# Repacking the high and low float32r parts of q and k for the causal score matmuls, with the copies, DMAs and semaphores that feed them

A Trainium2 kernel in raw Bass, reviewed for correctness before it was run.

## The reference

~~~python
import numpy as np
import jax
import jax.numpy as jnp
def _softmax(x, axis=-1):
    return jax.nn.softmax(x, axis=axis)
def _gelu(x):
    return jax.nn.gelu(x, approximate=True)
def _silu(x):
    return jax.nn.silu(x)
def _sigmoid(x):
    return jax.nn.sigmoid(x)
def _layernorm(x, axis=-1, eps=1e-05):
    m = jnp.mean(x, axis=axis, keepdims=True)
    v = jnp.var(x, axis=axis, keepdims=True)
    return (x - m) / jnp.sqrt(v + eps)
def _scatter_add(tgt, idx, src, axis=0):
    return tgt.at[idx].add(src)
def _segment_sum(src, seg, n):
    return jax.ops.segment_sum(src, seg, n)
kernel_name = 'mk_seq_preln_d1_jaxref_r2_430cbf'
def setup_inputs(seed: int=0):
    np.random.seed(seed)
    _w = jnp.asarray
    def _L0_attn_setup():
        import jax, jax.numpy as jnp
        import numpy as np
        B, T, D, H = (4, 1024, 512, 16)
        HD = D // H
        EPS = 1e-06
        def _phi(x):
            return jax.nn.elu(x) + 1.0
        def _linear_attn(x, Wq, bq, Wk, bk, Wv, bv, Wo, bo):
            b, t, d = x.shape
            def proj(W, bias):
                y = x @ W.T + bias
                return y.reshape(b, t, H, HD).transpose(0, 2, 1, 3)
            qp = _phi(proj(Wq, bq))
            kp = _phi(proj(Wk, bk))
            v = proj(Wv, bv)
            q_tm = qp.transpose(2, 0, 1, 3)
            k_tm = kp.transpose(2, 0, 1, 3)
            v_tm = v.transpose(2, 0, 1, 3)
            kv0 = jnp.zeros((b, H, HD, HD), dtype=x.dtype)
            ks0 = jnp.zeros((b, H, HD), dtype=x.dtype)
            def step(carry, inp):
                kv, ksum = carry
                kt, vt, qt = inp
                kv = kv + jnp.einsum('bhd,bhe->bhde', kt, vt)
                ksum = ksum + kt
                num = jnp.einsum('bhd,bhde->bhe', qt, kv)
                den = jnp.einsum('bhd,bhd->bh', qt, ksum)[..., None] + EPS
                return ((kv, ksum), num / den)
            _, out_tm = jax.lax.scan(step, (kv0, ks0), (k_tm, v_tm, q_tm))
            out = out_tm.transpose(1, 0, 2, 3).reshape(b, t, d)
            return out @ Wo.T + bo
        key = jax.random.key(seed)
        ks = jax.random.split(key, 9)
        s = 1.0 / np.sqrt(D)
        return {'x': jax.random.normal(ks[0], (B, T, D), dtype=jnp.float32), 'Wq': jax.random.normal(ks[1], (D, D), dtype=jnp.float32) * s, 'bq': jnp.zeros((D,), dtype=jnp.float32), 'Wk': jax.random.normal(ks[2], (D, D), dtype=jnp.float32) * s, 'bk': jnp.zeros((D,), dtype=jnp.float32), 'Wv': jax.random.normal(ks[3], (D, D), dtype=jnp.float32) * s, 'bv': jnp.zeros((D,), dtype=jnp.float32), 'Wo': jax.random.normal(ks[4], (D, D), dtype=jnp.float32) * s, 'bo': jnp.zeros((D,), dtype=jnp.float32)}
    _L0_attn_in = _L0_attn_setup()
    def _L0_ffn_setup():
        import jax, jax.numpy as jnp
        import numpy as np
        CAPACITY_FACTOR = 1.25
        key = jax.random.key(seed)
        ks = jax.random.split(key, 6)
        B, S, H, E = (4, 2048, 512, 8)
        scale = 1.0 / np.sqrt(H)
        return {'tokens': jax.random.normal(ks[0], (B, S, H), dtype=jnp.float32), 'gate_w': jax.random.normal(ks[1], (E, H), dtype=jnp.float32) * scale, 'w1': jax.random.normal(ks[2], (E, H, H), dtype=jnp.float32) * scale, 'b1': jax.random.normal(ks[3], (E, H), dtype=jnp.float32) * 0.01, 'w2': jax.random.normal(ks[4], (E, H, H), dtype=jnp.float32) * scale, 'b2': jax.random.normal(ks[5], (E, H), dtype=jnp.float32) * 0.01}
    _L0_ffn_in = _L0_ffn_setup()
    _d = {'L0_attn_x': _L0_attn_in['x'], 'L0_attn_Wq': _L0_attn_in['Wq'], 'L0_attn_bq': _L0_attn_in['bq'], 'L0_attn_Wk': _L0_attn_in['Wk'], 'L0_attn_bk': _L0_attn_in['bk'], 'L0_attn_Wv': _L0_attn_in['Wv'], 'L0_attn_bv': _L0_attn_in['bv'], 'L0_attn_Wo': _L0_attn_in['Wo'], 'L0_attn_bo': _L0_attn_in['bo'], 'L0_ffn_gate_w': _L0_ffn_in['gate_w'], 'L0_ffn_w1': _L0_ffn_in['w1'], 'L0_ffn_b1': _L0_ffn_in['b1'], 'L0_ffn_w2': _L0_ffn_in['w2'], 'L0_ffn_b2': _L0_ffn_in['b2']}
    _x0 = _d['L0_attn_x']
    _d['L0_attn_x'] = jax.random.normal(jax.random.fold_in(jax.random.key(seed), 1), (16, 1024, 512), dtype=_x0.dtype)
    del _x0
    return _d
def reference(L0_attn_x, L0_attn_Wq, L0_attn_bq, L0_attn_Wk, L0_attn_bk, L0_attn_Wv, L0_attn_bv, L0_attn_Wo, L0_attn_bo, L0_ffn_gate_w, L0_ffn_w1, L0_ffn_b1, L0_ffn_w2, L0_ffn_b2):
    def _L0_attn_ref(x, Wq, bq, Wk, bk, Wv, bv, Wo, bo):
        import jax, jax.numpy as jnp
        import numpy as np
        B, T, D, H = (4, 1024, 512, 16)
        HD = D // H
        EPS = 1e-06
        def _phi(x):
            return jax.nn.elu(x) + 1.0
        def _linear_attn(x, Wq, bq, Wk, bk, Wv, bv, Wo, bo):
            b, t, d = x.shape
            def proj(W, bias):
                y = x @ W.T + bias
                return y.reshape(b, t, H, HD).transpose(0, 2, 1, 3)
            qp = _phi(proj(Wq, bq))
            kp = _phi(proj(Wk, bk))
            v = proj(Wv, bv)
            q_tm = qp.transpose(2, 0, 1, 3)
            k_tm = kp.transpose(2, 0, 1, 3)
            v_tm = v.transpose(2, 0, 1, 3)
            kv0 = jnp.zeros((b, H, HD, HD), dtype=x.dtype)
            ks0 = jnp.zeros((b, H, HD), dtype=x.dtype)
            def step(carry, inp):
                kv, ksum = carry
                kt, vt, qt = inp
                kv = kv + jnp.einsum('bhd,bhe->bhde', kt, vt)
                ksum = ksum + kt
                num = jnp.einsum('bhd,bhde->bhe', qt, kv)
                den = jnp.einsum('bhd,bhd->bh', qt, ksum)[..., None] + EPS
                return ((kv, ksum), num / den)
            _, out_tm = jax.lax.scan(step, (kv0, ks0), (k_tm, v_tm, q_tm))
            out = out_tm.transpose(1, 0, 2, 3).reshape(b, t, d)
            return out @ Wo.T + bo
        return _linear_attn(x, Wq, bq, Wk, bk, Wv, bv, Wo, bo)
    def _L0_ffn_ref(tokens, gate_w, w1, b1, w2, b2):
        import jax, jax.numpy as jnp
        import numpy as np
        CAPACITY_FACTOR = 1.25
        B, S, H = tokens.shape
        E = gate_w.shape[0]
        N = B * S
        cap = int(CAPACITY_FACTOR * N / E)
        x = tokens.reshape(N, H)
        probs = jax.nn.softmax(x @ gate_w.T, axis=-1)
        top2_w, top2_idx = jax.lax.top_k(probs, 2)
        a_e = top2_idx.reshape(-1)
        a_w = top2_w.reshape(-1)
        tok_id = jnp.arange(2 * N) // 2
        counts = jnp.bincount(a_e, length=E)
        keep = counts <= cap
        valid = keep[a_e]
        onehot = jax.nn.one_hot(a_e, E, dtype=jnp.int32)
        pos = jnp.take_along_axis(jnp.cumsum(onehot, axis=0) - 1, a_e[:, None], axis=1)[:, 0]
        p = jnp.where(valid, jnp.minimum(pos, cap - 1), cap)
        x_a = x[tok_id]
        buf = jnp.zeros((E, cap + 1, H), dtype=x.dtype).at[a_e, p].set(x_a)
        h = jax.nn.silu(jnp.einsum('ech,efh->ecf', buf, w1) + b1[:, None, :])
        y = jnp.einsum('ecf,egf->ecg', h, w2) + b2[:, None, :]
        contrib = y[a_e, p] * (a_w * valid.astype(x.dtype))[:, None]
        out = contrib.reshape(N, 2, H).sum(axis=1)
        return out.reshape(B, S, H)
    x = L0_attn_x
    x = x + _L0_attn_ref(_layernorm(x, axis=-1), L0_attn_Wq, L0_attn_bq, L0_attn_Wk, L0_attn_bk, L0_attn_Wv, L0_attn_bv, L0_attn_Wo, L0_attn_bo)
    x = x + _L0_ffn_ref(_layernorm(x, axis=-1), L0_ffn_gate_w, L0_ffn_w1, L0_ffn_b1, L0_ffn_w2, L0_ffn_b2)
    return x
_drawn_inputs = setup_inputs
def setup_inputs(seed=0):
    import zlib
    import numpy as np
    out = dict(_drawn_inputs(seed))
    spreads = {'L0_attn_bq': (0.0, 0.8),
     'L0_attn_bk': (0.0, 0.8),
     'L0_attn_bv': (0.0, 0.1),
     'L0_attn_bo': (0.0, 0.1)}
    factors = {'L0_attn_Wq': 8.0, 'L0_attn_Wk': 4.611}
    for name, (base, spread) in spreads.items():
        noise = np.random.default_rng([zlib.crc32(name.encode()), seed]).standard_normal(out[name].shape)
        drawn = base * np.exp(spread * noise) if base else spread * noise
        out[name] = jnp.asarray(drawn.astype(out[name].dtype))
    for name, factor in factors.items():
        out[name] = (out[name] * factor).astype(out[name].dtype)
    return out
~~~

## The kernel before

This version passed the check below.

Parts that the change does not touch are left out, as marked.

~~~python
from contextlib import ExitStack
import numpy as np
import concourse.bass as bass
import concourse.mybir as mybir
F32 = mybir.dt.float32
F32R = mybir.dt.float32r
I32 = mybir.dt.int32
ALU = mybir.AluOpType
ACT = mybir.ActivationFunctionType
AXX = mybir.AxisListType.X
P = 128
HEADS, HD = 16, 32
D = HEADS * HD
KD = D // P
HPG = P // HD
TPB = 4
BT = TPB * P
E = 8
EH = E // 2
DH = D // 2
HW = DH + EH
LN_EPS = 1e-5
DEN_EPS = 1e-6
CAPACITY_FACTOR = 1.25
CREDIT = 2
NBANK = 4
CHUNKS = {(0, 0): [("Q", 0)], (0, 1): [("K", 0)], (0, 2): [("Q", 1)],
# ... lines 28 to 46 left out
USES = ring_uses()
BANK = {u: n % NBANK for n, u in enumerate(USES)}
def part_of(kind):
    return "attn" if kind in ("T", "O") else "turn" if kind == "X" else "proj"
def uses_of(parts):
    return [u for u in USES if part_of(u[0]) in parts]
def per_bank(parts):
    return [sum(BANK[u] == k for u in uses_of(parts)) for k in range(NBANK)]
ALL = ("attn", "proj", "turn")
class Step:
    def __init__(self, i, off, parts, base):
        self.i, self.off, self.parts, self.base = i, off, parts, base
    def has(self, part):
        return part in self.parts
    def lin(self, k, off, c=0):
        return self.i * (2 * k) + (k * off + c)
    def before(self, k):
        return self.base[k] if isinstance(self.i, int) else self.i * (2 * per_bank(ALL)[k]) + self.base[k]
    def use(self, u):
        k = BANK[u]
        rank = sum(BANK[v] == k for v in uses_of(self.parts)[:uses_of(self.parts).index(u)])
        n = self.base[k] + rank
        if isinstance(self.i, int):
# ... lines 70 to 74 left out
def choosing(dve, z, order, count, shape, scratch, done, before, exp_wait):
# ... lines 76 to 83 left out
    def pick(values, out):
        return [lambda: dve.tensor_reduce(top, values, AXX, ALU.max),
                lambda: dve.tensor_tensor(eq, values, top_wide, ALU.is_equal),
                lambda: dve.tensor_tensor(key, eq, order_wide, ALU.mult),
                lambda: dve.tensor_reduce(top, key, AXX, ALU.max),
                lambda: dve.tensor_tensor(out, key, top_wide, ALU.is_equal)]
    def sums():
        exp_wait()
        return dve.tensor_reduce(top, z, AXX, ALU.add)
    steps = [lambda: dve.tensor_reduce(top, z, AXX, ALU.max),
             lambda: dve.tensor_tensor(z, z, top_wide, ALU.subtract),
             sums,
             lambda: dve.reciprocal(top, top),
             lambda: dve.tensor_tensor(z, z, top_wide, ALU.mult),
             *pick(z, picked),
             lambda: dve.tensor_scalar(left, picked, -2.0, None, ALU.mult),
             lambda: dve.tensor_tensor(left, left, z, ALU.add),
             *pick(left, eq),
             lambda: dve.tensor_tensor(picked, picked, eq, ALU.add),
             lambda: dve.tensor_tensor(z, z, picked, ALU.mult),
             lambda: dve.tensor_reduce(count, picked.rearrange("p t e -> p e t"), AXX, ALU.add)]
    assert len(steps) == CHOOSE_STEPS
    return [lambda s=s: link(s()) for s in steps]
CHOOSE_STEPS, SHIFTED = 20, 2
def attention(nc, ctx, io, n_blocks, keepers, capacity):
# ... lines 109 to 111 left out
    def sb(name, shape, dt=F32):
        return ctx.enter_context(nc.sbuf_tensor(name, shape, dt))[:]
    def ps(name, shape):
        return ctx.enter_context(nc.psum_tensor(name, shape, F32))[:]
    def sem(name, credit=0):
        return Sem(ctx.enter_context(nc.semaphore(name)), credit)
    w_q = [sb(f"wq_{h}", [P, KD, D], F32R) for h in ("hi", "lo")]
    w_k = [sb(f"wk_{h}", [P, KD, D], F32R) for h in ("hi", "lo")]
    w_v = [sb(f"wv_{h}", [P, KD, 2, HW], F32R) for h in ("hi", "lo")]
    w_o = [sb(f"wo_{h}", [P, KD, 2, HW], F32R) for h in ("hi", "lo")]
    x_in = sb("x_in", [P, TPB, D])
    x_norm = sb("x_norm", [P, 2, D])
    xt = [sb(f"xt_{h}", [P, KD, BT], F32R) for h in ("hi", "lo")]
    q_raw = sb("q_raw", [P, KD, BT])
    q_div = sb("q_div", [P, KD, BT])
    q_hl = sb("q_hl", [P, KD, 2, P], F32R)
    k_hl = sb("k_hl", [P, KD, 2, P], F32R)
    q_diag = sb("q_diag", [P, KD, 2, HPG, P], F32R)
    k_t = sb("k_t", [P, 2, KD, BT])
    k_sum = sb("k_sum", [P, KD, BT])
    k_carry = sb("k_carry", [P, KD])
    e_tmp = sb("e_tmp", [P, 2, BT])
    v_tok = sb("v_tok", [P, TPB, D])
    k_tok = sb("k_tok", [P, D])
    s_mask = sb("s_mask", [P, 2, HPG, P])
    kv_diag = sb("kv_diag", [P, KD, P])
    o_t = [sb(f"o_{h}", [P, KD, P], F32R) for h in ("hi", "lo")]
    res = sb("res", [P, 2, D])
    den = sb("den", [P, BT])
    rden_high = sb("rden_high", [P, BT], F32R)
    rden = sb("rden", [P, BT], F32R)
    lo_rows = sb("lo_rows", [P, 1])
    causal = sb("causal", [P, P])
    diag_blocks = sb("diag_blocks", [P, P])
    head_cols = sb("head_cols", [P, HD])
    spread = sb("spread", [P, KD, P], F32R)
    bias = sb("bias", [P, 2, KD])
# ... lines 149 to 172 left out
    ring = ps("ring", [P, NBANK, 512])
    s_ps = ps("s_ps", [P, 2, HPG, P])
    num_ps = ps("num_ps", [P, KD, P])
    kv_ps = ps("kv_ps", [P, KD, P])
# ... lines 177 to 179 left out
    def repeat(ap, n):
        return ap.unsqueeze(1).to_broadcast([ap.shape[0], n, ap.shape[1]])
    stages = {"wq_t": q_raw, "wk_t": k_t[:, 0], "wv_t": v_tok, "wo_t": k_t[:, 1], "wo": q_div}
    split_of = {"wq_t": w_q, "wk_t": w_k, "wv_t": w_v, "wo_t": w_o}
    SPLITS = list(split_of)
    spread_f = s_mask[:, 0]
    low = s_mask[:, 1, 0, 0:KD * HPG].rearrange("p (g j) -> p g j", g=KD)
    w_load = {name: sem(f"load_{name}") for name in stages}
    ready = {name: sem(f"ready_{name}") for name in SPLITS}
# ... lines 189 to 192 left out
    COLS, ROWS, BIASES, CONSTS = 4 * 16, 2 * 16, 3, 16 + E
    READY = {"wq_t": 1, "wk_t": 1, "wv_t": 2, "wo_t": 4}
# ... lines 195 to 214 left out
    def split_high(act, name):
        act.wait_ge(w_load[name].handle, 16)
        stage, parts = weights(name)
        act.activation(parts[0], stage, ACT.Copy).then_inc(high_split.handle, 1)
    def split_low(dve, name):
        dve.wait_ge(high_split.handle, SPLITS.index(name) + 1)
        stage, parts = weights(name)
        dve.tensor_tensor(parts[1], stage, parts[0].bitcast(F32), ALU.subtract).then_inc(ready[name].handle, 1)
    def split_gates(dve, name, gates, n):
        w = split_of[name]
# ... lines 225 to 246 left out
    def sum_gates(pe):
# ... lines 248 to 250 left out
        for k in range(KD):
            for f in range(KD):
                pe.matmul(num_ps[:, 0, k * E:(k + 1) * E], stages["wo"][:, f, k * P:(k + 1) * P],
                          gw[:, f, :], start=f == 0, stop=f == KD - 1)
        for m, g in enumerate((gw, gw_bo)):
            for f in range(KD):
                mm = pe.matmul(kv_ps[:, 0, m * E:(m + 1) * E], ones, g[:, f, :],
                               start=f == 0, stop=f == KD - 1)
        mm.then_inc(gate_sums.handle, 1)
    def set_constants(pool):
        n = [0]
# ... lines 262 to 274 left out
        link(pool.memset(diag_blocks, 1.0))
        v = diag_blocks.rearrange("p (j e) -> p j e", j=HPG)
        link(pool.affine_select(out=v, in_=v, compare_op=ALU.is_ge, fill=0.0, base=0,
                                pattern=[[-HD, HPG], [0, HD]], channel_multiplier=1))
        link(pool.affine_select(out=v, in_=v, compare_op=ALU.is_ge, fill=0.0, base=HD - 1,
                                pattern=[[HD, HPG], [0, HD]], channel_multiplier=-1))
        link(pool.memset(head_cols, 0.0))
        for h in range(2):
            link(pool.tensor_copy(head_cols[:, h * HPG:(h + 1) * HPG], v[:, :, 0]))
        link(pool.memset(spread_f, 0.0))
        v = spread_f.rearrange("p g (j e) -> p g j e", j=HPG)
        for h in range(2):
            link(pool.affine_select(out=v, in_=v, compare_op=ALU.not_equal, fill=1.0, base=-h * HPG,
                                    pattern=[[-HD, KD], [-1, HPG], [0, HD]], channel_multiplier=1))
        link(pool.memset(low, 0.0))
        link(pool.affine_select(out=low, in_=low, compare_op=ALU.not_equal, fill=-1.0, base=-HPG,
                                pattern=[[-HD, KD], [-1, HPG]], channel_multiplier=1))
        for e in range(E):
            link(pool.memset(order[:, e:e + 1], float(E - e)))
        assert n[0] == CONSTS
        pool.wait_ge(row_load.handle, ROWS)
    full = [sem(f"ring_full{k}") for k in range(NBANK)]
    free = [sem(f"ring_free{k}", CREDIT) for k in range(NBANK)]
    x_load = [sem(f"x_load{c}") for c in range(TPB)]
    res_load = [sem(f"res_load{n}") for n in range(2)]
    hi_parts, lo_parts = sem("hi_parts"), sem("lo_parts")
    diag_load = [sem(f"diag_load{n}") for n in range(2)]
    stored = [sem(f"stored{n}", 16) for n in range(2)]
    x_stat, x_aggr, x_var, x_rstd, x_normed = (sem("x_stat"), sem("x_aggr"), sem("x_var"),
                                               sem("x_rstd"), sem("x_normed"))
    xt_hi, phi_relu, phi_exp = sem("xt_hi"), sem("phi_relu"), sem("phi_exp")
    k_scan, k_carried, prod = sem("k_scan"), sem("k_carried"), sem("prod")
    den_rec, rden_hi, rden_parts = sem("den_rec"), sem("rden_hi"), sem("rden_parts")
    scored, masked, summed = sem("scored", CREDIT), sem("masked", CREDIT), sem("summed")
    kv_done, kv_masked = sem("kv_done"), sem("kv_masked")
    o_hi, o_lo, res_bias = sem("o_hi"), sem("o_lo", CREDIT), sem("res_bias")
    x1_stat, x1_aggr = sem("x1_stat", CREDIT), sem("x1_aggr")
    gx_link, gx_done, z_link, z_done = sem("gx_link"), sem("gx_done"), sem("z_link"), sem("z_done", CREDIT)
    waited = {e.engine: sem(f"waited_{n}") for n, e in enumerate((nc.sync, nc.vector, nc.gpsimd))}
    def wait(eng, s, n):
        n = n + s.credit
        if not isinstance(n, int) or n > 0:
            eng.wait_ge(s.handle, n)
            if eng.engine == nc.sync.engine and not isinstance(n, int):
                eng.sem_inc(waited[eng.engine].handle, 1)
    def wait_alone(eng, s, n):
# ... lines 321 to 349 left out
    def base_at(t):
        return [a + b * t for a, b in zip(base_0, per_bank(ALL))]
    def run(eng, body, after_first=lambda: None):
        body(Step(0, -2, ("turn",), [0] * NBANK))
        after_first()
        body(Step(0, -1, ("proj", "turn"), base_m1))
        with eng.Fori(0, loops) as i:
            body(Step(i, 0, ALL, base_at(0)))
            body(Step(i, 1, ALL, base_at(1)))
        t = n_blocks - 2
        body(Step(0, t, ("attn", "proj"), base_at(t)))
        body(Step(0, t + 1, ("attn",), [a + b for a, b in zip(base_at(t), per_bank(("attn", "proj")))]))
    def kv_before(st, c):
        par = st.off % 2
        per = 2 * TPB - 1
        return st.i * per + (st.off // 2 * per + TPB * par + c)
    def first_tile(st, c):
        return st.off % 2 == 0 and c == 0
    def last_tile(st, c):
        return st.off % 2 == 1 and c == TPB - 1
    def phi_index(kind, g):
        return 2 * g + (kind == "K")
    chosen, exp_done, counted = sem("chosen"), sem("exp_done"), sem("counted")
    half = KD * BT // 2
    scratch = [buf.rearrange("p k t -> p (k t)")[:, h * half:(h + 1) * half] for buf in (x_in, k_sum)
               for h in range(2)]
    top_scratch = e_tmp[:, 0]
    assert n_blocks * TPB * E <= half and n_blocks * TPB <= BT
    PARTS = [(0, (n_blocks - 1) * TPB), ((n_blocks - 1) * TPB, n_blocks * TPB)]
    def part_steps(dve, m):
        a, b = PARTS[m]
        shape = [P, b - a, E]
        tiles = [s[:, 0:(b - a) * E].rearrange("p (t e) -> p t e", e=E) for s in scratch]
        return choosing(dve, z_all[:, a:b], order, count[:, m], shape, [*tiles, top_scratch[:, 0:b - a]],
                        chosen, m * CHOOSE_STEPS, lambda: wait(dve, exp_done, m + 1))
    def exponential(act, m):
        a, b = PARTS[m]
        wait(act, chosen, m * CHOOSE_STEPS + SHIFTED)
        done(exp_done, act.activation(z_all[:, a:b], z_all[:, a:b], ACT.Exp))
    block = ctx.enter_context(nc.Block())
    @block.sync
    def _(sp):
        def load_x(st):
            a = st.off + 2
            for c in range(TPB):
                if a > 0:
                    wait_alone(sp, x_normed, st.lin(TPB, a - 1, c + 1))
                sp.dma_start(x_in[:, c, :], x_t[st.lin(TPB, a, c), :, :]).then_inc(x_load[c].handle, 16)
        def load_diag(st, off, c, h):
            wait(sp, scored, st.lin(TPB * KD, off, (c - 1) * KD + 2 * h + 2))
            wait(sp, lo_parts, st.lin(4 * TPB, off, 4 * c + 2 * h + 1))
            for j in range(HPG):
                rows = slice(HD * j, HD * (j + 1))
                sp.dma_start(q_diag.bitcast(F32)[rows, 2 * h:2 * h + 2, :, j, :],
                             q_hl.bitcast(F32)[rows, 2 * h:2 * h + 2]
                             ).then_inc(diag_load[h].handle, 16)
        def load_res(st, off, c):
            if not (off == 0 and c < 2 and isinstance(st.i, int)):
                wait(sp, stored[c % 2], st.lin(TPB // 2 * 16, off, c // 2 * 16))
                wait_alone(sp, x1_stat, st.lin(TPB, off, c - 1))
            sp.dma_start(res[:, c % 2, :], x_t[st.lin(TPB, off, c), :, :]
                         ).then_inc(res_load[c % 2].handle, 16)
        def store(st, c):
            k, n = st.use(("O", (c, 1)))
            wait_alone(sp, free[k], n + 1)
            sp.dma_start(out_t[st.lin(TPB, st.off, c), :, :], res[:, c % 2, :]
                         ).then_inc(stored[c % 2].handle, 16)
        def body(st):
            t = st.off
            if not st.has("attn"):
                load_x(st)
                if st.has("proj"):
                    load_res(st, t + 1, 0)
                    for h in range(2):
                        load_diag(st, t + 1, 0, h)
                return
            for c in range(TPB):
                last = c == TPB - 1
                nxt = (t + 1, 0) if last else (t, c + 1)
                if c == 0 and st.has("turn"):
                    load_x(st)
                if not last or st.has("proj"):
                    for h in range(2):
                        load_diag(st, *nxt, h)
                if not st.has("proj") and c:
                    store(st, c - 1)
                if not last or st.has("proj"):
                    load_res(st, *nxt)
                if st.has("proj") or last:
                    store(st, c)
        give(sp, *stored)
        run(sp, body, lambda: load_weights(sp))
        for s in stored:
            wait(sp, s, n_blocks * TPB // 2 * 16)
    @block.tensor
    def _(pe):
        def turn(st, c):
            u = ("X", c)
            bank = claim(pe, st, u)
            wait(pe, x_normed, st.lin(TPB, st.off + 2, c + 1))
            for k in range(KD):
                mm = pe.transpose(bank[:, k * P:(k + 1) * P], x_norm[:, c % 2, k * P:(k + 1) * P], ident)
            filled(u, mm)
        def project(st, kind, g):
            u = (kind, g)
# ... lines 455 to 457 left out
            for k in range(KD):
                for a, b in ((0, 0), (0, 1), (1, 0)):
                    mm = pe.matmul(bank, w[a][:, k, g * P:(g + 1) * P], xt[b][:, k, :],
                                   start=n == 0, stop=n == 3 * KD - 1)
                    n += 1
            filled(u, mm)
        def two_halves(st, kind, c, rows, w):
            banks = [claim(pe, st, (kind, (c, h))) for h in range(2)]
            n = 0
            for k in range(KD):
                for a, b in ((0, 0), (0, 1), (1, 0)):
                    for h in range(2):
                        mm = pe.matmul(banks[h][:, 0:HW], rows[a](k), w[b][:, k, h, :],
                                       start=n == 0, stop=n == 3 * KD - 1)
                        if n == 3 * KD - 1:
                            filled((kind, (c, h)), mm)
                    n += 1
        def chunk(st, c, m):
            for kind, j in CHUNKS[c, m]:
                if j == 0 and not st.has("attn"):
                    name = f"w{kind.lower()}_t"
                    wait(pe, ready[name], READY[name])
                if kind != "V":
                    project(st, kind, j)
                else:
                    two_halves(st, "V", j, [lambda k, h=h: xt[h][:, k, j * P:(j + 1) * P] for h in range(2)], w_v)
        def denominators(st):
            u = ("DEN", 0)
            bank = claim(pe, st, u)
            wait(pe, prod, st.lin(KD, st.off + 1, KD))
            for g in range(KD):
                mm = pe.matmul(bank[g * HD:(g + 1) * HD, :], head_cols, k_sum[:, g, :], start=True, stop=True,
                               tile_position=(0, g * HD))
            filled(u, mm)
        def spread_reciprocals(st, groups):
            if groups[0] == 0:
                wait(pe, rden_parts, st.lin(1, st.off + 1, 1))
            for g in groups:
                u = ("R", g)
                bank = claim(pe, st, u)
                filled(u, pe.matmul(bank, spread[:, g, :], rden, start=True, stop=True))
        def scores(st, c, g):
            idx = st.lin(TPB * KD, st.off, c * KD + g)
            wait(pe, masked, idx - 1)
            if g % 2 == 0:
                wait(pe, lo_parts, st.lin(4 * TPB, st.off, 4 * c + g + 2))
                wait(pe, diag_load[g // 2], st.lin(TPB * 16 * HPG, st.off, (c + 1) * 16 * HPG))
            for n, (a, b) in enumerate(((0, 0), (0, 1), (1, 0))):
                mm = pe.matmul(s_ps[:, g % 2], k_hl[:, g, a], q_diag[:, g, b], start=n == 0, stop=n == 2)
            done(scored, mm)
        def turn_keys(st, c):
            u = ("T", c)
            bank = claim(pe, st, u)
            for g in range(KD):
                mm = pe.transpose(bank[:, g * P:(g + 1) * P], k_t[:, st.off % 2, g, c * P:(c + 1) * P], ident)
            filled(u, mm)
        def start_tile(st, c):
            scores(st, c, 0)
            scores(st, c, 1)
            turn_keys(st, c)
        def from_state(st, c):
            wait(pe, o_lo, st.lin(TPB, st.off, c))
            if first_tile(st, c):
                return
            wait(pe, kv_masked, kv_before(st, c))
            for g in range(KD):
                pe.matmul(num_ps[:, g], kv_diag[:, g], q_div[:, g, c * P:(c + 1) * P],
                          start=g == 0, stop=False, skip_group_check=True)
        def from_tile(st, c, g):
            wait(pe, masked, st.lin(TPB * KD, st.off, c * KD + g + 1))
            for j in range(HPG):
                col = (g * HPG + j) * HD
                mm = pe.matmul(num_ps[j * HD:(j + 1) * HD, g], v_tok[:, c, col:col + HD],
                               s_mask[:, g % 2, j], start=first_tile(st, c) and g == 0,
                               stop=g == KD - 1, skip_group_check=True, tile_position=(0, j * HD))
            if g == KD - 1:
                done(summed, mm)
        def add_state(st, c):
            if last_tile(st, c):
                return
            wait_free(pe, st, ("T", c))
            for g in range(KD):
                mm = pe.matmul(kv_ps[:, g], k_tok[:, g * P:(g + 1) * P], v_tok[:, c, g * P:(g + 1) * P],
                               start=first_tile(st, c) and g == 0, stop=g == KD - 1, skip_group_check=True)
            done(kv_done, mm)
        def body(st):
            attn, proj, turns = (st.has(p) for p in ALL)
            if not attn and not proj:
                for c in range(TPB):
                    turn(st, c)
                return
            for c in range(TPB):
# ... lines 550 to 554 left out
                if last and turns:
                    turn(st, 0)
                if c == 1 and not attn:
                    sum_gates(pe)
                if proj:
# ... lines 560 to 586 left out
                if last and turns:
                    turn(st, 3)
                if not proj and not last:
                    start_tile(st, c + 1)
                if attn:
                    wait(pe, o_lo, st.lin(TPB, st.off, c + 1))
                    two_halves(st, "O", c, [lambda k, h=h: o_t[h][:, k, :] for h in range(2)], w_o)
        give(pe, scored)
        pe.wait_ge(ident_set.handle, 1)
        run(pe, body)
        wait(pe, chosen, 2 * CHOOSE_STEPS)
        for m in range(2):
            mm = pe.matmul(ring[:, 0, 0:E], ones, count[:, m], start=m == 0, stop=m == 1)
        done(counted, mm)
    @block.scalar
    def _(act):
# ... lines 603 to 608 left out
                wait_step_before(act, st, kind)
            n = st.lin(2 * KD, st.off + 1, phi_index(kind, g) + 1)
            done(phi_relu, act.activation(e_tmp[:, m], bank, ACT.Relu, bias=bias_n[:, m, g:g + 1], scale=-1.0))
            wait(act, phi_relu, n)
            done(phi_exp, act.activation(e_tmp[:, m], e_tmp[:, m], ACT.Exp, scale=-1.0))
        def turn_hi(st, c):
            bank = wait_full(act, st, ("X", c))
            done(xt_hi, act.activation(xt[0][:, :, c * P:(c + 1) * P], bank.rearrange("p (k t) -> p k t", k=KD),
                                       ACT.Copy))
        def chunk(st, c, m):
            for kind, j in CHUNKS[c, m]:
                if kind != "V":
                    relu_exp(st, kind, j)
        def high_parts(st, off, c, h):
            gs, t = slice(2 * h, 2 * h + 2), slice(c * P, (c + 1) * P)
            wait(act, diag_load[h], st.lin(TPB * 16 * HPG, off, c * 16 * HPG))
            if off > st.off:
                wait_free(act, st, ("R", 2 * h + 1))
            done(hi_parts, act.activation(q_hl[:, gs, 0], q_div[:, gs, t], ACT.Copy))
            wait(act, scored, st.lin(TPB * KD, off, (c - 1) * KD + 2 * h + 2))
            done(hi_parts, act.activation(k_hl[:, gs, 0], k_t[:, off % 2, gs, t], ACT.Copy))
        def next_high(st, c, h):
            if c < TPB - 1:
                if st.has("attn"):
                    high_parts(st, st.off, c + 1, h)
            elif st.has("proj"):
                high_parts(st, st.off + 1, 0, h)
        def body(st):
            attn, proj, turns = (st.has(p) for p in ALL)
            if not attn and not proj:
                for c in range(TPB):
                    turn_hi(st, c)
                return
            for c in range(TPB):
                last = c == TPB - 1
                if last and proj:
                    u = ("DEN", 0)
                    release(u, act.activation(den, wait_full(act, st, u), ACT.Copy, bias=DEN_EPS))
                if attn:
                    u = ("T", c)
                    release(u, act.activation(k_tok, wait_full(act, st, u), ACT.Copy))
                if last and turns:
                    turn_hi(st, 0)
                if c in (1, 2) and not attn:
                    split_high(act, ("wv_t", "wo_t")[c - 1])
                if proj:
                    chunk(st, c, 0)
                if last and turns:
                    turn_hi(st, 1)
                if last and proj:
                    wait(act, den_rec, st.lin(1, st.off + 1, 1))
                    done(rden_hi, act.activation(rden_high, den, ACT.Copy))
                next_high(st, c, 0)
                if proj:
                    chunk(st, c, 1)
                if c == 0 and not proj:
                    exponential(act, 0)
                if attn:
                    wait(act, summed, st.lin(TPB, st.off, c + 1))
                    done(o_hi, act.activation(o_t[0], num_ps, ACT.Copy))
                if last and turns:
                    turn_hi(st, 2)
# ... lines 671 to 679 left out
        load_biases(act)
        run(act, body, split_first)
        exponential(act, 1)
    @block.vector
    def _(dve):
        def mask_scores(st, c, g):
            idx = st.lin(TPB * KD, st.off, c * KD + g)
            wait(dve, scored, idx + 1)
            done(masked, dve.tensor_tensor(s_mask[:, g % 2], s_ps[:, g % 2], repeat(causal, HPG), ALU.mult))
        def mask_state(st, c):
            if not last_tile(st, c):
                wait(dve, kv_done, kv_before(st, c) + 1)
                done(kv_masked, dve.tensor_tensor(kv_diag, kv_ps, repeat(diag_blocks, KD), ALU.mult))
        def phi(st, kind, g):
# ... lines 694 to 696 left out
            par = (st.off + 1) % 2
            out = k_t[:, par, g] if m else q_raw[:, g]
            release(u, dve.scalar_tensor_tensor(out, bank, bias[:, m, g:g + 1], e_tmp[:, m], ALU.add, ALU.max))
        def key_sums(st, g):
            par = (st.off + 1) % 2
            out = k_t[:, par, g]
            n = st.lin(KD, st.off + 1, g + 1)
            wait_free(dve, st, ("K", g))
# ... lines 705 to 749 left out
        def residual(st, c):
# ... lines 751 to 763 left out
            done(x1_aggr, dve.bn_aggr(mv1[:, c], stats1[:, c]))
        def body(st):
            attn, proj, turns = (st.has(p) for p in ALL)
            if not attn:
# ... lines 768 to 855 left out
        def choose_more(n):
            for step in first_part[:n]:
                step()
            del first_part[:n]
        run(dve, body, set_first)
        assert not first_part
        wait(dve, z_done, n_blocks)
        for step in part_steps(dve, 1):
# ... lines 864 to 869 left out
    def _(pool):
# ... lines 871 to 876 left out
        def products(st, g):
            wait(pool, k_carried, st.lin(KD, st.off + 1, g + 1))
            done(prod, pool.tensor_tensor(k_sum[:, g], k_sum[:, g], q_raw[:, g], ALU.mult))
        def linked(s, st, off, per):
            n = [0]
            def link(ins):
                n[0] += 1
                done(s, ins)
                wait(pool, s, st.lin(per, off, n[0]))
            return link
        def gate_in(st):
# ... lines 888 to 895 left out
        def logits(st):
# ... lines 897 to 901 left out
            link(pool.tensor_scalar(var1, mv1[:, :, 1], LN_EPS, None, ALU.add))
            link(pool.tensor_tensor(rstd1, var1, neg_half, ALU.pow))
            link(pool.tensor_tensor(z_b, repeat(g_sum, TPB), over(mv1[:, :, 0:1], E), ALU.mult))
            link(pool.tensor_tensor(z_b, gate_x[:, b], z_b, ALU.subtract))
            link(pool.tensor_tensor(z_b, z_b, gate_o, ALU.add))
            tiles = st.lin(TPB, st.off)
            link(pool.tensor_tensor(z_all[:, bass.ds(tiles, TPB), :], z_b, over(rstd1, E), ALU.mult))
            done(z_done, pool.tensor_copy(keepers["moments"][:, bass.ds(tiles, TPB), 0:1], mv1[:, :, 0:1]))
            pool.tensor_copy(keepers["moments"][:, bass.ds(tiles, TPB), 1:2], rstd1.unsqueeze(2))
        def chunk(st, c, m):
            for kind, j in CHUNKS[c, m]:
                if kind == "K":
                    products(st, j)
        def low_parts(st, off, c, h):
            gs, t = slice(2 * h, 2 * h + 2), slice(c * P, (c + 1) * P)
            for n, (parts, whole) in enumerate(((q_hl, q_div[:, gs, t]), (k_hl, k_t[:, off % 2, gs, t]))):
                wait(pool, hi_parts, st.lin(4 * TPB, off, 4 * c + 2 * h + n + 1))
                done(lo_parts, pool.tensor_tensor(parts[:, gs, 1], whole, parts.bitcast(F32)[:, gs, 0],
                                                  ALU.subtract))
        def next_low(st, c, h):
            if c < TPB - 1:
                if st.has("attn"):
                    low_parts(st, st.off, c + 1, h)
            elif st.has("proj"):
                low_parts(st, st.off + 1, 0, h)
        def body(st):
            attn, proj, turns = (st.has(p) for p in ALL)
            if not attn and not proj:
                rstds(st)
                return
            for c in range(TPB):
                last = c == TPB - 1
                if proj:
                    chunk(st, c, 0)
                next_low(st, c, 0)
                if attn:
                    wait(pool, res_load[c % 2], st.lin(TPB // 2 * 16, st.off, (c // 2 + 1) * 16))
                    done(res_bias, pool.tensor_tensor(res[:, c % 2], res[:, c % 2], bo_row, ALU.add))
                if c == 1 and turns:
                    rstds(st)
                if proj:
                    chunk(st, c, 1)
                next_low(st, c, 1)
                if proj:
                    chunk(st, c, 2)
                if last and proj:
                    gate_in(st)
                if last and attn:
                    logits(st)
        give(pool, z_done)
        set_constants(pool)
        run(pool, body, lambda: pool.memset(q_diag.bitcast(F32), 0.0))
def experts(nc, io, n_blocks, keepers):
    wts, keep, any_kept, moments, ident = (keepers[n] for n in ("z_all", "keep", "any_kept", "moments", "ident"))
    out_b = io["out"].rearrange("(n c p) d -> n p c d", c=TPB, p=P)
    with ExitStack() as ctx:
        def sb(name, shape, dt=F32):
            return ctx.enter_context(nc.sbuf_tensor(name, shape, dt))[:]
        def sem(name, credit=0):
            return Sem(ctx.enter_context(nc.semaphore(name)), credit)
        w1 = sb("e_w1", [P, 2, KD, D])
        w2 = sb("e_w2", [P, 2, KD, D])
        b1 = sb("e_b1", [P, 2, KD])
        b2 = sb("e_b2", [P, 2, D])
        acc = sb("e_acc", [P, TPB, D])
        norm = sb("e_norm", [P, TPB, D])
        mom = sb("e_mom", [P, TPB, 2])
# ... lines 969 to 972 left out
        pt = ctx.enter_context(nc.psum_tensor("e_pt", [P, TPB, 512], F32))[:]
        ph = ctx.enter_context(nc.psum_tensor("e_ph", [P, 2, 512], F32))[:]
        py = ctx.enter_context(nc.psum_tensor("e_py", [P, 2, 512], F32))[:]
# ... lines 976 to 979 left out
        out_store, passed = sem("e_out_store", 16), {e.engine: sem(f"e_passed{n}") for n, e in
                                                     enumerate((nc.sync, nc.vector))}
        def wait(eng, s, n):
            eng.wait_ge(s.handle, n + s.credit)
# ... lines 984 to 987 left out
        def give(eng, *sems):
            for s in sems:
                eng.sem_inc(s.handle, s.credit)
        def over_experts(eng, i, body):
            with eng.Fori(0, E // 2) as j:
                for n in range(2):
                    body(n, i * (E // 2) + j + 1, j * 2 + n, i * E + j * 2 + n)
        block = ctx.enter_context(nc.Block())
        def where_kept(eng, body):
            flag = eng.value_load(any_kept[0:1, 0:1], min_val=0, max_val=1)
            with eng.If(flag > 0):
                with eng.Fori(0, n_blocks) as i:
                    body(i)
        @block.sync
        def _(sp):
            def body(i):
                wait(sp, out_store, i * 16)
                sp.dma_start(acc, out_b[i, :, :, :]).then_inc(x1_load.handle, 16)
# ... lines 1006 to 1018 left out
            give(sp, out_store)
            where_kept(sp, body)
            flag = sp.value_load(any_kept[0:1, 0:1], min_val=0, max_val=1)
            with sp.If(flag > 0):
                sp.wait_ge(out_store.handle, (n_blocks + 1) * 16)
        @block.vector
        def _(dve):
            def body(i):
                tiles = bass.ds(i * TPB, TPB)
                wait(dve, x1_load, (i + 1) * 16)
# ... lines 1029 to 1048 left out
        def _(pe):
            def body(i):
                for c in range(TPB):
                    wait(pe, normed, i * TPB + c + 1)
# ... lines 1053 to 1077 left out
        def _(act):
            def body(i):
                for c in range(TPB):
                    wait(act, turned, i * TPB + c + 1)
# ... lines 1082 to 1090 left out
def program(nc, io, n_tok):
    n_tiles = n_tok // P
    with ExitStack() as keep:
        def sb(name, shape, dt=F32):
            return keep.enter_context(nc.sbuf_tensor(name, shape, dt))[:]
# ... lines 1096 to 1102 left out
def kernel(L0_attn_x, L0_attn_Wq, L0_attn_bq, L0_attn_Wk, L0_attn_bk, L0_attn_Wv, L0_attn_bv, L0_attn_Wo,
# ... lines 1104 to 1116 left out
    io = {name[3:]: nc.dram_tensor(name, a.shape, mybir.dt.from_np(a.dtype), kind="ExternalInput").ap()
          for name, a in arrays.items()}
    io["out"] = nc.dram_tensor("out", (n_tok, D), F32, kind="ExternalOutput").ap()
# ... lines 1120 to 1123 left out
~~~

## The change

Each score group was three 512-column float32r matmuls: high·high, high·low and low·high. The change keeps one 512-column high·high matmul and folds both cross terms into two 256-column matmuls, one per pair of heads. For each pair, its own 64 rows of `k_more`/`q_more` hold k high against q low, and the other 64 rows hold k low against q high. ScalarE now writes `q_high` block-diagonally in place, GpSimd writes the low parts, and four DMAs per half tile move the parts that must change rows.

~~~diff
--- before.py
+++ after.py
@@ -123,11 +123,13 @@
     x_norm = sb("x_norm", [P, 2, D])
     xt = [sb(f"xt_{h}", [P, KD, BT], F32R) for h in ("hi", "lo")]
     q_raw = sb("q_raw", [P, KD, BT])
     q_div = sb("q_div", [P, KD, BT])
-    q_hl = sb("q_hl", [P, KD, 2, P], F32R)
-    k_hl = sb("k_hl", [P, KD, 2, P], F32R)
-    q_diag = sb("q_diag", [P, KD, 2, HPG, P], F32R)
+    k_high = sb("k_high", [P, KD, P], F32R)
+    k_low = sb("k_low", [P, KD, P], F32R)
+    k_more = sb("k_more", [P, KD, 2, P], F32R)
+    q_high = sb("q_high", [P, KD, HPG, P], F32R)
+    q_more = sb("q_more", [P, KD, 2, 2, P], F32R)
     k_t = sb("k_t", [P, 2, KD, BT])
     k_sum = sb("k_sum", [P, KD, BT])
     k_carry = sb("k_carry", [P, KD])
     e_tmp = sb("e_tmp", [P, 2, BT])
@@ -297,9 +299,10 @@
     free = [sem(f"ring_free{k}", CREDIT) for k in range(NBANK)]
     x_load = [sem(f"x_load{c}") for c in range(TPB)]
     res_load = [sem(f"res_load{n}") for n in range(2)]
     hi_parts, lo_parts = sem("hi_parts"), sem("lo_parts")
-    diag_load = [sem(f"diag_load{n}") for n in range(2)]
+    cleared = sem("cleared")
+    more_load = [sem(f"more_load{n}") for n in range(2)]
     stored = [sem(f"stored{n}", 16) for n in range(2)]
     x_stat, x_aggr, x_var, x_rstd, x_normed = (sem("x_stat"), sem("x_aggr"), sem("x_var"),
                                                sem("x_rstd"), sem("x_normed"))
     xt_hi, phi_relu, phi_exp = sem("xt_hi"), sem("phi_relu"), sem("phi_exp")
@@ -362,8 +365,12 @@
     def kv_before(st, c):
         par = st.off % 2
         per = 2 * TPB - 1
         return st.i * per + (st.off // 2 * per + TPB * par + c)
+    PAIR_ROWS = [slice(2 * HD * p, 2 * HD * (p + 1)) for p in range(2)]
+    HIGHS, LOWS, MORES = 3 + HPG, 1 + HPG, 4 * 16
+    def parts_count(st, per, off, c, h, n):
+        return st.lin(per * 2 * TPB, off, per * (2 * c + h) + n)
     def first_tile(st, c):
         return st.off % 2 == 0 and c == 0
     def last_tile(st, c):
         return st.off % 2 == 1 and c == TPB - 1
@@ -394,16 +401,19 @@
             for c in range(TPB):
                 if a > 0:
                     wait_alone(sp, x_normed, st.lin(TPB, a - 1, c + 1))
                 sp.dma_start(x_in[:, c, :], x_t[st.lin(TPB, a, c), :, :]).then_inc(x_load[c].handle, 16)
-        def load_diag(st, off, c, h):
-            wait(sp, scored, st.lin(TPB * KD, off, (c - 1) * KD + 2 * h + 2))
-            wait(sp, lo_parts, st.lin(4 * TPB, off, 4 * c + 2 * h + 1))
-            for j in range(HPG):
-                rows = slice(HD * j, HD * (j + 1))
-                sp.dma_start(q_diag.bitcast(F32)[rows, 2 * h:2 * h + 2, :, j, :],
-                             q_hl.bitcast(F32)[rows, 2 * h:2 * h + 2]
-                             ).then_inc(diag_load[h].handle, 16)
+        def load_more(st, off, c, h):
+            gs = slice(2 * h, 2 * h + 2)
+            wait(sp, hi_parts, parts_count(st, HIGHS, off, c, h, HIGHS))
+            for p in range(2):
+                sp.dma_start(q_more.bitcast(F32)[PAIR_ROWS[1 - p], gs, p],
+                             q_high.bitcast(F32)[PAIR_ROWS[p], gs, 2 * p:2 * p + 2]
+                             ).then_inc(more_load[h].handle, 16)
+            wait(sp, lo_parts, parts_count(st, LOWS, off, c, h, 1))
+            for p in range(2):
+                sp.dma_start(k_more.bitcast(F32)[PAIR_ROWS[1 - p], gs, p],
+                             k_low.bitcast(F32)[PAIR_ROWS[p], gs]).then_inc(more_load[h].handle, 16)
         def load_res(st, off, c):
             if not (off == 0 and c < 2 and isinstance(st.i, int)):
                 wait(sp, stored[c % 2], st.lin(TPB // 2 * 16, off, c // 2 * 16))
                 wait_alone(sp, x1_stat, st.lin(TPB, off, c - 1))
@@ -420,18 +430,18 @@
                 load_x(st)
                 if st.has("proj"):
                     load_res(st, t + 1, 0)
                     for h in range(2):
-                        load_diag(st, t + 1, 0, h)
+                        load_more(st, t + 1, 0, h)
                 return
             for c in range(TPB):
                 last = c == TPB - 1
                 nxt = (t + 1, 0) if last else (t, c + 1)
                 if c == 0 and st.has("turn"):
                     load_x(st)
                 if not last or st.has("proj"):
                     for h in range(2):
-                        load_diag(st, *nxt, h)
+                        load_more(st, *nxt, h)
                 if not st.has("proj") and c:
                     store(st, c - 1)
                 if not last or st.has("proj"):
                     load_res(st, *nxt)
@@ -499,12 +509,14 @@
         def scores(st, c, g):
             idx = st.lin(TPB * KD, st.off, c * KD + g)
             wait(pe, masked, idx - 1)
             if g % 2 == 0:
-                wait(pe, lo_parts, st.lin(4 * TPB, st.off, 4 * c + g + 2))
-                wait(pe, diag_load[g // 2], st.lin(TPB * 16 * HPG, st.off, (c + 1) * 16 * HPG))
-            for n, (a, b) in enumerate(((0, 0), (0, 1), (1, 0))):
-                mm = pe.matmul(s_ps[:, g % 2], k_hl[:, g, a], q_diag[:, g, b], start=n == 0, stop=n == 2)
+                wait(pe, lo_parts, parts_count(st, LOWS, st.off, c, g // 2, LOWS))
+                wait(pe, more_load[g // 2], st.lin(TPB * MORES, st.off, (c + 1) * MORES))
+            pe.matmul(s_ps[:, g % 2], k_high[:, g], q_high[:, g], start=True, stop=False, skip_group_check=True)
+            for p in range(2):
+                mm = pe.matmul(s_ps[:, g % 2, 2 * p:2 * p + 2], k_more[:, g, p], q_more[:, g, p],
+                               start=False, stop=p == 1, skip_group_check=True)
             done(scored, mm)
         def turn_keys(st, c):
             u = ("T", c)
             bank = claim(pe, st, u)
@@ -620,14 +632,18 @@
                 if kind != "V":
                     relu_exp(st, kind, j)
         def high_parts(st, off, c, h):
             gs, t = slice(2 * h, 2 * h + 2), slice(c * P, (c + 1) * P)
-            wait(act, diag_load[h], st.lin(TPB * 16 * HPG, off, c * 16 * HPG))
+            wait(act, scored, st.lin(TPB * KD, off, (c - 1) * KD + 2 * h + 2))
+            k = k_t[:, off % 2, gs, t]
+            done(hi_parts, act.activation(k_high[:, gs], k, ACT.Copy))
+            for p, rows in enumerate(PAIR_ROWS):
+                done(hi_parts, act.activation(k_more[rows, gs, p], k[rows], ACT.Copy))
             if off > st.off:
                 wait_free(act, st, ("R", 2 * h + 1))
-            done(hi_parts, act.activation(q_hl[:, gs, 0], q_div[:, gs, t], ACT.Copy))
-            wait(act, scored, st.lin(TPB * KD, off, (c - 1) * KD + 2 * h + 2))
-            done(hi_parts, act.activation(k_hl[:, gs, 0], k_t[:, off % 2, gs, t], ACT.Copy))
+            for j in range(HPG):
+                rows = slice(HD * j, HD * (j + 1))
+                done(hi_parts, act.activation(q_high[rows, gs, j], q_div[rows, gs, t], ACT.Copy))
         def next_high(st, c, h):
             if c < TPB - 1:
                 if st.has("attn"):
                     high_parts(st, st.off, c + 1, h)
@@ -650,8 +666,10 @@
                 if last and turns:
                     turn_hi(st, 0)
                 if c in (1, 2) and not attn:
                     split_high(act, ("wv_t", "wo_t")[c - 1])
+                if c == 0 and not attn:
+                    wait(act, cleared, 2)
                 if proj:
                     chunk(st, c, 0)
                 if last and turns:
                     turn_hi(st, 1)
@@ -913,12 +931,18 @@
                 if kind == "K":
                     products(st, j)
         def low_parts(st, off, c, h):
             gs, t = slice(2 * h, 2 * h + 2), slice(c * P, (c + 1) * P)
-            for n, (parts, whole) in enumerate(((q_hl, q_div[:, gs, t]), (k_hl, k_t[:, off % 2, gs, t]))):
-                wait(pool, hi_parts, st.lin(4 * TPB, off, 4 * c + 2 * h + n + 1))
-                done(lo_parts, pool.tensor_tensor(parts[:, gs, 1], whole, parts.bitcast(F32)[:, gs, 0],
-                                                  ALU.subtract))
+            wait(pool, hi_parts, parts_count(st, HIGHS, off, c, h, 1))
+            done(lo_parts, pool.tensor_tensor(k_low[:, gs], k_t[:, off % 2, gs, t],
+                                              k_high.bitcast(F32)[:, gs], ALU.subtract))
+            wait(pool, hi_parts, parts_count(st, HIGHS, off, c, h, HIGHS))
+            for j in range(HPG):
+                wait(pool, lo_parts, parts_count(st, LOWS, off, c, h, 1 + j))
+                rows = slice(HD * j, HD * (j + 1))
+                done(lo_parts, pool.tensor_tensor(q_more[rows, gs, j // 2, j % 2], q_div[rows, gs, t],
+                                                  q_high.bitcast(F32)[rows, gs, j], ALU.subtract))
+            wait(pool, lo_parts, parts_count(st, LOWS, off, c, h, LOWS))
         def next_low(st, c, h):
             if c < TPB - 1:
                 if st.has("attn"):
                     low_parts(st, st.off, c + 1, h)
@@ -947,11 +971,14 @@
                 if last and proj:
                     gate_in(st)
                 if last and attn:
                     logits(st)
+        def clear():
+            done(cleared, pool.memset(q_more.bitcast(F32), 0.0))
+            done(cleared, pool.memset(q_high.bitcast(F32), 0.0))
         give(pool, z_done)
         set_constants(pool)
-        run(pool, body, lambda: pool.memset(q_diag.bitcast(F32), 0.0))
+        run(pool, body, clear)
 def experts(nc, io, n_blocks, keepers):
     wts, keep, any_kept, moments, ident = (keepers[n] for n in ("z_all", "keep", "any_kept", "moments", "ident"))
     out_b = io["out"].rearrange("(n c p) d -> n p c d", c=TPB, p=P)
     with ExitStack() as ctx:
~~~

## The check

The check is the build for the chip, then a run in the instruction-level simulator with its race detector on. The run must end, and the outputs must be finite and agree with the reference within bounds. The ways it can end:

A. it passes
B. a data race: two accesses to the same memory (SBUF, PSUM or DRAM) that nothing orders, a PSUM bank conflict among them
C. a semaphore race: a wait that different increments can meet, or an increment or clear that is not ordered with a wait and can change what the wait sees
D. deadlock or hang: instructions wait on each other for ever, whether the build finds the cycle, the simulator stops, or the run times out
E. NaN or inf turns up in an output or on the way
F. wrong values: finite, but they differ from the reference by more than the check allows
G. a read of memory that was never written or still holds another tile's data, or an access out of bounds
H. the build refuses the kernel: no space, an operand or instruction that the hardware rules do not allow, or a check of the builder such as low-precision accumulation
I. the chip stops the program with an error

## The review, before the run

**Algebra and layout.** For pair p, rows `PAIR_ROWS[p]` of `k_more[:, g, p]` hold k high, and those of `q_more[:, g, p]` hold q low on the diagonal. Rows `PAIR_ROWS[1 - p]` receive `k_low[PAIR_ROWS[p]]` and `q_high[PAIR_ROWS[p], gs, 2 * p:2 * p + 2]`, with the same row shift on both. The contraction gives kh·ql + kl·qh for heads 2p and 2p+1, the same three products as before. DMA shapes match: [64,2,2,128] for q and [64,2,128] for k. Both sides are bitcast to F32, so no DMA casts.

**Zeros.** Off-diagonal blocks of `q_high`, and of the pool-written rows of `q_more`, come only from `clear()`. ScalarE runs `wait(act, cleared, 2)` in step -1 at c == 0, before its first `high_parts` at c == 3. GpSimd's low parts, SP's DMAs and PE inherit that order through `hi_parts`. The clear needs only GpSimd's constants, `row_load` and `rstds` of step -2, so ScalarE's wait closes no cycle.

**Counts.**
- `hi_parts` rises by 1 + 2 + 4 = 7 = `HIGHS` per half tile.
- `lo_parts` rises by 1 + 4 = 5 = `LOWS`.
- `more_load[h]` rises by 4·16 = 64 = `MORES` per tile.
- `parts_count` uses k = per·8, so one loop trip of two blocks adds 112 and 80, which matches the increments.
- For off = 0, c = 0 the `scored` wait is 0 for h = 0 and 2 for h = 1, met by the credit.
- SP's wait for `LOWS` count 1 is `k_low`, GpSimd's first write of the half.

**Least trusted place: ScalarE's k_t read in `high_parts`.** It now comes before `wait_free(act, st, ("R", 2 * h + 1))`, which used to cover it. For the next block's tile 0 another order is needed. At the top of c == 3 ScalarE consumes ("DEN", 0). PE's `denominators` waits for all four `prod`. GpSimd's `products` waits for `k_carried`, and VectorE's `key_sums` begins with `wait_free(dve, st, ("K", g))`. All k_t writes therefore precede the read. Later tiles read a block finished in the previous step.

**Reuse.** ScalarE first waits for `scored` of the previous tile's group 2h+1. PE's score at g = 2h waited for all `LOWS` and all `MORES` of that tile. This replaces the old explicit `diag_load` wait. GpSimd and SP start only after new `hi_parts` counts, so they inherit it. GpSimd and the DMA may write `q_more` together, but at different (row, p) bytes.

**GpSimd completion order.** The four 32-row subtractions use different cores, and the Trainium skill's GPSIMD Engine Reference says consecutive Pool instructions are no barrier between cores. Each is preceded by a wait on the previous `lo_parts` count, and the function ends waiting for `LOWS`, so increments stay in order.

**PSUM.** The first matmul has `start=True` over the whole 512-column bank; the two later ones add to columns already written. Under the skill's PSUM page those bits are set, so they accumulate. Only the second half sees `stop`, the same pattern as `num_ps` and `kv_ps` with `skip_group_check`. The double buffer is still guarded by `masked` at idx - 1.

**Deadlock.** `high_parts` still needs `scored` and R free at the same program point, in swapped order. No engine needs the intermediate q result to produce either. SP's new full `hi_parts` wait implies the `scored` wait it had before.

**Space and legality.** Old buffers: 4096 + 4096 + 16384 = 24576 B per partition. New: 2048 + 2048 + 4096 + 8192 + 8192 = 24576 B. Partition starts are 0/32/64/96 with counts of 32 or 64. Matmul operands are all F32R.

**Numerics.** Same rounding and products; only the summation order differs. A remaining risk is an unshown wait on `hi_parts` or `lo_parts` with old counts.

Chances: A 86, B 4, C 2, D 2, E 1, F 2, G 1, H 2, I 0.

Forecast: A

## The result

The version passed the check.

## An earlier try

An earlier version of this change failed with a data race:

~~~text
RaceCondition: Serialization hazard (Pool instruction with Q7 core 2 reading SBUF partitions 32-47 then Pool instruction with Q7 core 0 reading SBUF partitions 32-47): the earlier instruction is Pool instruction #41 and engine Pool is only synchronized with Pool instructions through #40 when the current instruction issues; two Q7 cores both reading, or both writing, the same 16 SBUF partitions at the same time can corrupt data and hang the Pool engine (seen on trn2 hardware). Make the Pool engine wait for the earlier instruction's completion before it issues the current one.
Earlier instruction:
I-5282 :  PL TensorTensor wait:S[hi_parts]>=1 out=[dt.float32r@k_low_set:[[512, 128], [1, 256]]] in=[dt.float32@k_t_set:[[4096, 128], [512, 2], [1, 128]], dt.float32@k_high_set:[[512, 128], [1, 256]]] op=AluOpType.subtract  update:S[lo_parts]++1
Current instruction:
I-5285 :  PL TensorTensor out=[dt.float32r@q_more_set+65664:[[2048, 32], [512, 2], [1, 128]]] in=[dt.float32@q_div_set+65536:[[2048, 32], [512, 2], [1, 128]], dt.float32@q_high_set+65664:[[2048, 32], [512, 2], [1, 128]]] op=AluOpType.subtract  update:S[lo_parts]++1
~~~

From that version to this one:

~~~diff
--- before.py
+++ after.py
@@ -931,21 +931,23 @@
                 if kind == "K":
                     products(st, j)
         def low_parts(st, off, c, h):
             gs, t = slice(2 * h, 2 * h + 2), slice(c * P, (c + 1) * P)
             wait(pool, hi_parts, parts_count(st, HIGHS, off, c, h, 1))
             done(lo_parts, pool.tensor_tensor(k_low[:, gs], k_t[:, off % 2, gs, t],
                                               k_high.bitcast(F32)[:, gs], ALU.subtract))
             wait(pool, hi_parts, parts_count(st, HIGHS, off, c, h, HIGHS))
             for j in range(HPG):
+                wait(pool, lo_parts, parts_count(st, LOWS, off, c, h, 1 + j))
                 rows = slice(HD * j, HD * (j + 1))
                 done(lo_parts, pool.tensor_tensor(q_more[rows, gs, j // 2, j % 2], q_div[rows, gs, t],
                                                   q_high.bitcast(F32)[rows, gs, j], ALU.subtract))
+            wait(pool, lo_parts, parts_count(st, LOWS, off, c, h, LOWS))
         def next_low(st, c, h):
             if c < TPB - 1:
                 if st.has("attn"):
                     low_parts(st, st.off, c + 1, h)
             elif st.has("proj"):
                 low_parts(st, st.off + 1, 0, h)
         def body(st):
             attn, proj, turns = (st.has(p) for p in ALL)
             if not attn and not proj:
~~~

## Why

**GpSimd's narrow subtractions.** This is where the earlier try failed. Its low parts ran `k_low` on 128 partitions and then four 32-row subtractions. The one wait between them was on ScalarE's `hi_parts`, which says nothing of `k_low`'s completion.

The report pairs the first `k_low` with an instruction whose `q_div` offset is 65536. A `q_div` row holds 4·512 = 2048 elements, so that is partition 32. The `q_high` offset 65664 is 32·2048 + 128, so j = 1, with h = 0 in tile 0 of the first block.

The report says core 2 read partitions 32-47 for `k_low`, and core 0 read the same partitions for the narrow instruction. So the narrow instruction's cores do not follow the partition numbers that a full-width instruction uses. The two could read the same partitions at once from different cores.

The passing version adds `wait(pool, lo_parts, parts_count(st, LOWS, off, c, h, 1 + j))`. In that half the counts are:
- j = 0 waits for 1, which is `k_low` finished.
- j = 1 waits for 2, which is `k_low` and j = 0 finished.
- j = 3 waits for 4.

The closing wait for `LOWS` = 5 separates j = 3 from the next full-width Pool work. One such instruction is the `res_bias` addition, whose own wait is only on `res_load`. Each half adds five, so a block adds 40 and a trip of two blocks adds 80, as `st.lin(per * 2 * TPB, ...)` counts.

The previous half is complete before `k_low` starts, and j = 0 waits for it. So the first increment of a half can only be `k_low`, and SP's wait for 1 is enough to read it.

**Reuse of the packed buffers.** ScalarE waits for `scored` of group 2h+1 of the previous tile. PE's group 2h had already waited for all `LOWS` and all `MORES`, so the reads by GpSimd and the DMAs were finished too. `hi_parts` then gates GpSimd and SP for the new tile. Waiting for fewer than 64 a tile on `more_load` could leave a DMA still reading when ScalarE overwrites (not run).

**Earlier read of `k_t`.** The k copies now come before the wait for ("R", 2h+1). For the next block's tile 0, ScalarE has already consumed DEN. DEN waits for four `prod`, each `prod` for `k_carried`, and `key_sums` begins by waiting for K to be free. The writes of `k_t` come before that.

**Zeros.** `wait(act, cleared, 2)` stands in step -1 before the first `high_parts`.

**PSUM.** The 512-column matmul has `start=True`; the two 256-column matmuls use `start=False` on columns it wrote, so they add. `start=True` on a pair would overwrite that pair's high product (not run).

**Not settled.** The failing run stopped at one pair of instructions. It does not show that each of the five added waits is needed, nor whether another hazard stood behind the first. Parts of `key_sums` and of the wait helpers are left out, so the `k_t` chain rests on the visible lines and on the pass.

## On a chip

The pass shows the ordering under the simulator's rules; the error margin of float32r products on a chip and any gain in speed rest on nothing shown. The accumulation of the pair matmuls onto the first one rests on the trn2 behaviour of the written-bits that the Trainium skill's PSUM page gives. The tool message says the Pool hazard has been seen on trn2 hardware, so the waits matter there too.

## The review in hindsight

The forecast was right. The deciding step was the Pool paragraph: "Each is preceded by a wait on the previous `lo_parts` count, and the function ends waiting for `LOWS`". Those are exactly the lines added between the failing try and this version.

The reason given there misses the reported hazard, though its conclusion about the order of increments holds. The review says the four subtractions "use different cores" and treats the waits as keeping increments in order. Different cores would follow if a core kept its absolute partitions for a 32-row instruction as well, which the earlier report contradicts. That report has core 0 reading partitions 32-47 for the j = 1 instruction, while core 2 reads them for the full-width one. The reported danger was that overlap of reads, between a full-width instruction and a narrow one that starts at partition 32. The review also ranked the `k_t` read as least trusted, while the place that had failed in the earlier try was the Pool sequence. The counts, the zeros, the reuse chain and the byte sum agree with the pass.

## What to carry to other kernels

When one GpSimd operation is split into operations on fewer partitions, look at every pair of Pool instructions, neighbours or not, that have no completion wait between them and whose start partition or width differs; the reported pair had another narrow subtraction between its two. Two that only read the same partitions can still be a hazard, because different Q7 cores may serve them. Put a wait on the earlier instruction's completion between them, and another before the next full-width instruction. Then recount the semaphore per half, per block and per trip, and update every engine that waits on it.
